# A change to a kernel

A Trainium2 kernel in raw Bass. Each change is traced through the code before it is run; then its result is given, and at the end why.

## The inputs

The reference program's inputs, by name, type and shape:

~~~text
x: float32 [128, 128, 256]
adj: int32 [128, 128, 128]
L0_gnn_weight: float32 [3, 256, 256]
L0_gnn_w_ih: float32 [768, 256]
L0_gnn_w_hh: float32 [768, 256]
L0_gnn_b_ih: float32 [768]
L0_gnn_b_hh: float32 [768]
L1_gnn_W: float32 [256, 256]
L1_gnn_a: float32 [1, 512]
~~~

## The kernel

This version passes the check below. Parts that the changes do not touch are left out, as marked.

~~~python
from contextlib import ExitStack
import concourse.bass as bass
from concourse import mybir
F32 = mybir.dt.float32
F32R = mybir.dt.float32r
F16 = mybir.dt.float16
I32 = mybir.dt.int32
ALU = mybir.AluOpType
ACT = mybir.ActivationFunctionType
AX_X = mybir.AxisListType.X
AX_XY = mybir.AxisListType.XY
AX_XYZ = mybir.AxisListType.XYZ
P = 128
D = 256
KC = D // P
GROUP = 4
T = GROUP * P
LAYERS = 3
# ... lines 19 to 22 left out
HSCALE = 2048.0
NSCALE = 16.0
VSCALE = 16.0
PSCALE = 16384.0
WTOP = 16384.0
ONE_BIT = 8388609.0
TINY = 1e-20
# ... lines 30 to 107 stand in the diff
    return p * 4 + 2 * a + c + 1
def per_graph(p, a, b):
    return p * 8 + 4 * a + b + 1
def per_gate(p, a, layer, c):
    return p * 12 + 4 * layer + 2 * a + c + 1
def per_later_layer(p, a, layer, c):
    return p * 8 + 4 * (layer - 1) + 2 * a + c + 1
def per_load(p):
    return p * 16 + 16
def wait_reached(engine, semaphore, count):
    if not (isinstance(count, int) and count < 1):
        engine.wait_ge(semaphore, count)
def graph_blocks(nc, x, adj, weight, w_ih, w_hh, b_ih, b_hh, att_w, att_a, out):
    graphs = x.shape[0]
    pairs = graphs // (2 * GROUP)
    assert x.shape[1:] == (P, D) and weight.shape[0] == LAYERS and graphs == pairs * 2 * GROUP
    ctx = ExitStack()
    with ctx:
        def sb(name, shape, dtype):
            return ctx.enter_context(nc.sbuf_tensor(name, shape, dtype))
        def sem(name):
            return ctx.enter_context(nc.semaphore(name))
        ident = sb("ident", [P, P], F32)
        wi_hi = sb("wi_hi", [P, LAYERS, KC, 3 * D], F16)
        wi_lo = sb("wi_lo", [P, LAYERS, KC, 3 * D], F16)
        wh_hi = sb("wh_hi", [P, KC, 3 * D], F16)
        wh_lo = sb("wh_lo", [P, KC, 3 * D], F16)
# ... lines 135 to 146 left out
        quarter, per_d, eps, minus_half = (consts[:, i, :] for i in range(4))
        def both(name, shape, dtype):
            return [sb(f"{name}{a}", shape, dtype) for a in range(2)]
# ... lines 150 to 160 stand in the diff
        def bank(name):
            return ctx.enter_context(nc.psum_tensor(name, [P, 512], F32))
        nb_bank, t_bank = bank("nb_bank"), bank("t_bank")
# ... lines 164 to 167 left out
        x_in_loaded = [sem(f"x_in_loaded{a}") for a in range(2)]
        adj_in_loaded = [sem(f"adj_in_loaded{a}") for a in range(2)]
        relu_gnn_ready, first_h_hi_ready = sem("relu_gnn_ready"), sem("first_h_hi_ready")
        adj_s_ready, first_h_lo_ready = sem("adj_s_ready"), sem("first_h_lo_ready")
# ... lines 172 to 181 stand in the diff
        def dram_group(view, index):
            return view[bass.ds(index, 1)].rearrange("n t b d -> (n t) b d")
        def exists(p):
            return not isinstance(p, int) or 0 <= p < pairs
        def load_gnn(sp, p, a):
            index = sp.snap(p * 2 + a)
            wait_reached(sp, relu_gnn_ready, per_group(p - 1, a))
            sp.dma_start(x_in[a][:], dram_group(x_v, index)).then_inc(x_in_loaded[a], 16)
            wait_reached(sp, adj_s_ready, per_group(p - 1, a))
            sp.dma_start(adj_in[a][:], dram_group(adj_v, index)).then_inc(adj_in_loaded[a], 16)
        def statistics(kind, source):
            for b in range(GROUP):
                last = nc.vector.bn_stats(stats[kind][:, b, :], source[:, b, :])
            last.then_inc(stats_ready[kind], 1)
        def stats_gnn(dve, p, a):
            dve.wait_ge(x_in_loaded[a], per_load(p))
            wait_reached(dve, ln_step["gnn"], (per_group(p, a) - 1) * LN_STEPS)
            statistics("gnn", x_in[a])
            dve.wait_ge(adj_in_loaded[a], per_load(p))
            wait_reached(dve, nb_done, per_gate(p - 1, a, 2, 1))
            nc.vector.tensor_scalar(adj_s[a][:], adj_in[a][:], 0.0, NSCALE / HSCALE, ALU.not_equal,
                                    ALU.mult).then_inc(adj_s_ready, 1)
# ... lines 204 to 211 stand in the diff
            for b in range(GROUP):
# ... lines 213 to 227 stand in the diff
            base = (per_group(p, a) - 1) * LN_STEPS
            st = stats[kind]
            total, gap, m2, gap2, gap2_4, m2_d, var, rstd, scaled, shift, var_eps = ln[kind]
            step = ln_step[kind]
            pool.wait_ge(stats_ready[kind], per_group(p, a))
            wait_reached(pool, last_read, per_group(p, a) - 1)
            nc.gpsimd.tensor_tensor(total, st[:, :, 1], st[:, :, 4], ALU.add).then_inc(step, 1)
# ... lines 235 to 247 left out
            pool.wait_ge(step, base + 8)
            nc.gpsimd.tensor_tensor(rstd, var_eps, minus_half, ALU.pow).then_inc(step, 1)
            pool.wait_ge(step, base + 9)
            nc.gpsimd.tensor_tensor(shift, scaled, rstd, ALU.mult).then_inc(step, 1)
        def products(bank_ap, terms, start=True, stop=True):
            todo = [m for w_hi, w_lo, d_hi, d_lo in terms for m in ((w_hi, d_hi), (w_hi, d_lo), (w_lo, d_hi))]
            for i, (w, d) in enumerate(todo):
# ... lines 255 to 296 stand in the diff
                                    ALU.subtract).then_inc(nb_lo_ready, 1)
        with ExitStack() as setup:
            def tmp(name, shape, dtype=F32):
                return setup.enter_context(nc.sbuf_tensor(name, shape, dtype))
            raw_ih = tmp("raw_ih", [P, GATES, D])
            raw_hh = tmp("raw_hh", [P, GATES, D])
            raw_w = tmp("raw_w", [P, LAYERS, KC, D])
# ... lines 304 to 326 left out
            COLS = (slice(0, 2 * D), slice(2 * D, 3 * D))
# ... lines 328 to 337 left out
            def setup_order(fill, side):
                for n, (what, where, which) in enumerate(fills):
                    fill(n, what, where, which)
                    if n == transposed - 1 and "peaks" in side:
                        side["peaks"]()
                    for stage, *group in SETUP_SIDE.get(n, ()):
                        if stage in side:
                            side[stage](0, *group)
# ... lines 346 to 359 left out
            with nc.Block() as block:
                @block.sync
                def _(sp):
                    ih_v = w_ih.rearrange("(c p) e -> p c e", p=P)
                    for half in range(2):
                        sp.dma_start(raw_ih[:, 3 * half:3 * half + 3], ih_v[:, 3 * half:3 * half + 3]).then_inc(
                            loaded["ih_tail" if half else "ih"], 16)
                    sp.dma_start(raw_w[:], weight.rearrange("l (c p) e -> p l c e", p=P)).then_inc(loaded["w"], 16)
                    sp.dma_start(raw_hh[:], w_hh.rearrange("(c p) e -> p c e", p=P)).then_inc(loaded["hh"], 16)
# ... lines 369 to 374 stand in the diff
                        sp.dma_start(bih[:], b_ih.rearrange("(c p) -> p c", p=P)).then_inc(loaded["bih"], 16)
                        sp.dma_start(bhh[:], b_hh.rearrange("(c p) -> p c", p=P)).then_inc(loaded["bhh"], 16)
                @block.gpsimd
                def _(pool):
                    nc.gpsimd.memset(ident[:], 0.0).then_inc(ident_ready, 1)
                    nc.gpsimd.memset(quarter, 0.25)
                    nc.gpsimd.memset(per_d, 1.0 / D)
# ... lines 382 to 389 left out
                def _(pe):
                    def fill(n, what, where, which):
# ... lines 392 to 415 left out
                        elif what == "att":
                            for j in range(KC):
                                last = nc.tensor.transpose(bank[:, j * P:(j + 1) * P],
                                                           raw_att[:, j, where * P:(where + 1) * P], ident[:])
                        elif what == "col":
                            for i in range(2):
                                for j in range(KC):
                                    last = nc.tensor.matmul(bank[:, i * D:(i + 1) * D],
                                                            att_col[:, i, j:j + 1].broadcast_to([P, P]),
                                                            raw_att[:, j, :], start=(j == 0), stop=(j == KC - 1))
                        else:
                            layer, k = where
                            cols = COLS[which]
                            pe.wait_ge(bank_read, transposed)
                            last = products(bank[:, 0:cols.stop - cols.start],
                                            [(w_hi[:, layer, e, k * P:(k + 1) * P], w_lo[:, layer, e, k * P:(k + 1) * P],
# ... lines 432 to 439 stand in the diff
                        if which[0] == "peak":
                            return
                        if n == transposed + 1:
                            act.wait_ge(scale_step, SCALED)
                        hi, _, scale = split_target(*which)
                        act.wait_ge(bank_full, n + 1)
# ... lines 446 to 452 stand in the diff
                    def peak(i, raw, axis, *whats):
                        for what in whats:
                            dve.wait_ge(loaded[what], 16)
# ... lines 456 to 485 left out
                    def fill(n, *which):
# ... lines 487 to 490 left out
                        hi, lo, scale = split_target(*which)
# ... lines 492 to 495 left out
                        hi = hi.bitcast(F32) if hi.dtype == F32R else hi
                        nc.vector.scalar_tensor_tensor(lo, banks[n % len(banks)][:, 0:lo.shape[-1]], scale, hi,
                                                       ALU.mult, ALU.subtract).then_inc(bank_read, 1)
                    def reduce_peaks():
                        peak(0, raw_ih, AX_XY, "ih", "ih_tail")
                        peak(1, raw_w, AX_XYZ, "w")
                        peak(2, raw_hh, AX_XY, "hh")
                        peak(3, raw_att, AX_XY, "att").then_inc(peaks_ready, 1)
# ... lines 504 to 510 stand in the diff
                    nc.vector.tensor_tensor(b_rz[:], bih[:, 0:4], bhh[:, 0:4], ALU.add).then_inc(bias_step, 1)
                    dve.wait_ge(bias_step, 1)
# ... lines 513 to 518 stand in the diff
        s12 = both("s12", [P, GROUP, 2], F32)
        row_scale = both("row_scale", [P, GROUP], F32)
        relu_att = sb("relu_att", [P, GROUP, D], F32)
        dot_terms = sb("dot_terms", [P, GROUP, 2, D], F32)
        vt_hi = sb("vt_hi", [P, KC, T], F16)
        vt_lo = sb("vt_lo", [P, KC, T], F16)
        hn_b = [sb(f"hn_b{c}", [P, T], F32) for c in range(2)]
# ... lines 526 to 528 left out
        n_out = [sb(f"n_out{c}", [P, T], F32) for c in range(2)]
        diff = [sb(f"diff{c}", [P, T], F32) for c in range(2)]
# ... lines 531 to 541 left out
        def after_gates(p):
            return isinstance(p, int) and p == pairs - 1
        def scores_bank(p, a):
            return hn_bank if after_gates(p) and a == 1 else s_bank
        def gather_bank(p, half):
            return r_bank if after_gates(p) and half == 1 else s_bank
        def attend_bank(p, half):
            return (z_bank, nb_bank)[half] if after_gates(p) else w_bank
# ... lines 550 to 563 stand in the diff
        rn_ready, n_pre_ready, diff_ready, zdiff_ready, h_ready = (sem("rn_ready"), sem("n_pre_ready"),
                                                                   sem("diff_ready"), sem("zdiff_ready"),
                                                                   sem("h_ready"))
        ht_lo_ready = sem("ht_lo_ready")
        u_lo_ready, vt_lo_ready, pt_lo_ready = sem("u_lo_ready"), sem("vt_lo_ready"), sem("pt_lo_ready")
        dots_ready = sem("dots_ready")
# ... lines 570 to 572 left out
        inv_ready, row_scale_ready, out_ready = sem("inv_ready"), sem("row_scale_ready"), sem("out_ready")
# ... lines 574 to 581 left out
        def all_pairs(engine, gate, side):
            for stage, *which in HEAD:
                if stage in side:
                    side[stage](0, *which)
            slots(0, gate, side)
            with engine.Fori(1, pairs - 1) as p:
                slots(p, gate, side)
            slots(pairs - 1, gate, side)
            for stage, *which in TAIL:
                if stage in side:
                    side[stage](pairs - 1, *which)
        with nc.Block() as block:
            @block.sync
            def _(sp):
# ... lines 596 to 622 stand in the diff
            def _(pe):
                def gate(p, a, layer, name, c):
# ... lines 625 to 637 stand in the diff
                        products(hn_bank[:], from_h).then_inc(hn_done, 1)
                    elif name == "r":
                        wait_reached(pe, tanh_r_ready, n - 1)
                        products(r_bank[:], from_h, stop=False)
                        if c == 0:
                            pe.wait_ge(nb_lo_ready, per_gate(p, a, layer, 1))
                        products(r_bank[:], from_nb, start=False).then_inc(r_done, 1)
                    elif name == "in":
                        wait_reached(pe, n_pre_ready, n - 1)
                        products(in_bank[:], from_nb).then_inc(in_done, 1)
                    else:
                        wait_reached(pe, tanh_z_ready, n - 1)
# ... lines 650 to 670 stand in the diff
                        pe.wait_ge(hn_ready, per_gate(p, 1, LAYERS - 1, 1))
                    else:
                        wait_reached(pe, vt_lo_ready, per_chunk(p, a, 0) - 1)
                    for b in range(GROUP):
                        last = nc.tensor.transpose(scores_bank(p, a)[:, b * P:(b + 1) * P],
                                                   s12[a][:, b, 1:2].broadcast_to([P, P]), ident[:])
                    last.then_inc(s2_done, 1)
                def probs_transpose(p, a):
                    pe.wait_ge(prob_ready, per_group(p, a))
                    for b in range(GROUP):
                        last = nc.tensor.transpose(s_bank[:, b * P:(b + 1) * P], prob[:, b, :], ident[:])
                    last.then_inc(probs_t_done, 1)
                def gather(p, a, half):
# ... lines 684 to 692 left out
                    for k in range(KC):
                        for i in range(2):
                            b = 2 * half + i
                            target = gather_bank(p, half)[:, (2 * k + i) * P:(2 * k + i + 1) * P]
                            cols = slice(k * P, (k + 1) * P)
                            last = products(target, [(u_hi[a][:, b, cols], u_lo[a][:, b, cols],
                                                      pt_hi[:, b, :], pt_lo[:, b, :])])
                    last.then_inc(gather_done, 1)
                def attend(p, a, half):
                    n = per_chunk(p, a, half)
                    pe.wait_ge(vt_lo_ready, n)
                    if after_gates(p) and a == 0:
                        pe.wait_ge(tanh_z_ready, per_gate(p, 1, LAYERS - 1, 1))
                        pe.wait_ge(nb_lo_ready, per_gate(p, 1, LAYERS - 1, 1))
                    else:
                        wait_reached(pe, out_ready, n - 2 if after_gates(p) else n - 1)
                    for i in range(2):
                        nodes = slice((2 * half + i) * P, (2 * half + i + 1) * P)
                        last = products(attend_bank(p, half)[:, i * D:(i + 1) * D],
                                        [(vt_hi[:, k, nodes], vt_lo[:, k, nodes], wa_hi[:, k, :], wa_lo[:, k, :])
# ... lines 713 to 719 stand in the diff
            def _(act):
                def gate(p, a, layer, name, c):
                    n = per_gate(p, a, layer, c)
                    if name == "hn":
                        act.wait_ge(hn_done, n)
# ... lines 725 to 727 left out
                    elif name == "r":
                        act.wait_ge(r_done, n)
                        wait_reached(act, rn_ready, n - 2)
                        nc.scalar.activation(tanh_r[c][:], r_bank[:], ACT.Tanh, bias=b_rz[:, c:c + 1],
                                             scale=down_half).then_inc(tanh_r_ready, 1)
                    elif name == "z":
                        act.wait_ge(n_pre_ready, n)
                        wait_reached(act, h_ready, n - 2)
                        nc.scalar.activation(n_out[c][:], n_pre[c][:], ACT.Tanh,
                                             bias=bih[:, 4 + c:5 + c]).then_inc(n_ready, 1)
                        act.wait_ge(z_done, n)
                        wait_reached(act, zdiff_ready, n - 2)
                        nc.scalar.activation(tanh_z[c][:], z_bank[:], ACT.Tanh, bias=b_rz[:, 2 + c:3 + c],
# ... lines 741 to 747 stand in the diff
                    wait_reached(act, dots_ready, per_group(p, a) - 1)
                    act.wait_ge(ln_step["att"], per_group(p, a) * LN_STEPS)
                    norm("att", x_res[a], relu_att, relu_att_ready)
                def split_att(p, a):
# ... lines 752 to 761 stand in the diff
                    for b in range(GROUP):
                        last = nc.scalar.activation(prob[:, b, :], score[:, b, :], ACT.Exp,
                                                    bias=minus_max[:, b:b + 1], accum_out=row_sum[:, b:b + 1])
                    last.then_inc(prob_ready, 1)
                def probs_transpose(p, a):
                    act.wait_ge(probs_t_done, per_group(p, a))
                    wait_reached(act, gather_done, per_chunk(p, a, 0) - 1)
                    nc.scalar.activation(pt_hi[:].rearrange("p b t -> p (b t)"), s_bank[:], ACT.Copy,
                                         scale=PSCALE).then_inc(pt_hi_ready, 1)
                def gather(p, a, half):
                    act.wait_ge(gather_done, per_chunk(p, a, half))
                    wait_reached(act, attend_done, per_chunk(p, a, 0) - 1)
                    nc.scalar.activation(vt_hi[:, :, 2 * P * half:2 * P * (half + 1)],
                                         gather_bank(p, half)[:].rearrange("p (k t) -> p k t", k=KC), ACT.Copy,
# ... lines 776 to 782 stand in the diff
            @block.vector
            def _(dve):
                def gate(p, a, layer, name, c):
                    n = per_gate(p, a, layer, c)
                    if name == "r":
# ... lines 788 to 790 left out
                        nc.vector.scalar_tensor_tensor(n_pre[c][:], tanh_r[c][:], 1.0, hn_b[c][:], ALU.add,
                                                       ALU.mult).then_inc(rn_ready, 1)
                    elif name == "in":
                        dve.wait_ge(rn_ready, n)
                        dve.wait_ge(in_done, n)
                        nc.vector.scalar_tensor_tensor(n_pre[c][:], in_bank[:], down_gate, n_pre[c][:], ALU.mult,
                                                       ALU.add).then_inc(n_pre_ready, 1)
                def update(p, a, layer, c):
# ... lines 799 to 805 stand in the diff
                                                   ALU.mult).then_inc(zdiff_ready, 1)
                    dve.wait_ge(zdiff_ready, n)
                    nc.vector.scalar_tensor_tensor(ht[a][:, c, :], diff[c][:], 0.5, n_out[c][:], ALU.mult,
                                                   ALU.add).then_inc(h_ready, 1)
# ... lines 810 to 825 stand in the diff
                    part = x_res[a][:, :, c * P:(c + 1) * P]
                    nc.vector.tensor_tensor(part, part, t_bank[:].rearrange("p (b t) -> p b t", b=GROUP),
                                            ALU.add).then_inc(x1_ready, 1)
                def split_att(p, a):
                    dve.wait_ge(u_hi_ready, per_group(p, a))
                    wait_reached(dve, gather_done, per_chunk(p, 0, 0) - 1)
                    nc.vector.scalar_tensor_tensor(u_lo[a][:], relu_att[:], HSCALE, u_hi[a][:], ALU.mult,
                                                   ALU.subtract).then_inc(u_lo_ready, 1)
                def dots(p, a, half):
                    for b in (2 * half, 2 * half + 1):
                        for i in range(2):
                            last = nc.vector.tensor_tensor_reduce(dot_terms[:, b, i, :], relu_att[:, b, :],
# ... lines 838 to 841 left out
                def scores(p, a):
# ... lines 843 to 874 left out
                def gather(p, a, half):
                    dve.wait_ge(vt_hi_ready, per_chunk(p, a, half))
                    part = slice(2 * P * half, 2 * P * (half + 1))
                    nc.vector.scalar_tensor_tensor(vt_lo[:, :, part],
                                                   gather_bank(p, half)[:].rearrange("p (k t) -> p k t", k=KC),
                                                   VSCALE / (HSCALE * PSCALE), vt_hi[:, :, part],
                                                   ALU.mult, ALU.subtract).then_inc(vt_lo_ready, 1)
# ... lines 882 to 904 stand in the diff
        "L1_gnn_a"]
def kernel(**inputs):
# ... lines 907 to 920 left out
~~~

## The check

Each version is built for the chip and then run in the instruction-level simulator with its race detector on. The run must end, and the outputs must be finite and agree with the reference within bounds. A version can fail by a data race, a semaphore race, a deadlock, NaN or inf, wrong values, a read of memory that it has not written, or a refusal by the build. The simulator fills memory that was never written with NaN and refuses most reads of bytes that still belong to an earlier tile.

## Change 1, to the kernel above

~~~diff
--- before.py
+++ after.py
@@ -30,78 +30,72 @@
 STEPS = ("hn0", "r0", "in0", "z0", "hn1", "r1", "in1", "z1")
 SIDE = {
     (0, 0): [("residual", 1, 0, -1), ("update", 1, 2, 1, -1)],
-    (0, 1): [("first_transpose", 1, 0, 0)],
+    (0, 1): [("load_gnn", 0, 1)],
     (0, 2): [("neighbours", 1, 0, 0, 0)],
     (0, 3): [("residual", 1, 1, -1), ("split_att", 0, -1)],
-    (0, 4): [("first_transpose", 1, 1, 0), ("update", 0, 0, 0, 0)],
+    (0, 4): [("update", 0, 0, 0, 0), ("split_state", 0, 1, 0, 0), ("transpose", 0, 1, 0, 0)],
     (0, 5): [("neighbours", 1, 0, 1, 0), ("dots", 0, 0, -1)],
     (0, 6): [("stats_att", 1, -1)],
     (0, 7): [("dots", 0, 1, -1)],
-    (1, 0): [("update", 0, 0, 1, 0)],
-    (1, 1): [("transpose", 0, 1, 0, 0)],
-    (1, 2): [("split_state", 0, 1, 0, 0), ("apply_att", 1, -1)],
-    (1, 3): [("transpose", 0, 1, 1, 0)],
-    (1, 4): [("update", 1, 0, 0, 0), ("neighbours", 0, 1, 0, 0)],
-    (1, 5): [("split_state", 0, 1, 1, 0)],
-    (1, 6): [("neighbours", 0, 1, 1, 0)],
+    (1, 0): [("update", 0, 0, 1, 0), ("split_state", 0, 1, 1, 0), ("transpose", 0, 1, 1, 0)],
+    (1, 2): [("neighbours", 0, 1, 0, 0), ("apply_att", 1, -1), ("load_gnn", 1, 1)],
+    (1, 4): [("update", 1, 0, 0, 0), ("split_state", 1, 1, 0, 0), ("transpose", 1, 1, 0, 0)],
+    (1, 5): [("neighbours", 0, 1, 1, 0)],
     (1, 7): [("split_att", 1, -1)],
-    (2, 0): [("update", 1, 0, 1, 0)],
-    (2, 1): [("transpose", 1, 1, 0, 0), ("scores", 0, -1)],
-    (2, 2): [("split_state", 1, 1, 0, 0)],
+    (2, 0): [("update", 1, 0, 1, 0), ("split_state", 1, 1, 1, 0), ("transpose", 1, 1, 1, 0)],
+    (2, 1): [("scores", 0, -1)],
+    (2, 2): [("neighbours", 1, 1, 0, 0)],
     (2, 3): [("softmax", 0, -1)],
-    (2, 4): [("update", 0, 1, 0, 0), ("split_state", 1, 1, 1, 0), ("neighbours", 1, 1, 0, 0)],
-    (2, 5): [("transpose", 1, 1, 1, 0)],
+    (2, 4): [("update", 0, 1, 0, 0), ("split_state", 0, 2, 0, 0), ("transpose", 0, 2, 0, 0)],
+    (2, 5): [("neighbours", 1, 1, 1, 0)],
     (2, 6): [("probs_transpose", 0, -1)],
-    (2, 7): [("neighbours", 1, 1, 1, 0)],
-    (3, 0): [("update", 0, 1, 1, 0)],
-    (3, 1): [("transpose", 0, 2, 0, 0), ("gather", 0, 0, -1)],
-    (3, 2): [("split_state", 0, 2, 0, 0), ("dots", 1, 0, -1)],
-    (3, 3): [("transpose", 0, 2, 1, 0), ("gather", 0, 1, -1)],
-    (3, 4): [("update", 1, 1, 0, 0), ("neighbours", 0, 2, 0, 0), ("dots", 1, 1, -1)],
-    (3, 5): [("split_state", 0, 2, 1, 0), ("attend", 0, 0, -1)],
-    (3, 6): [("neighbours", 0, 2, 1, 0)],
+    (3, 0): [("update", 0, 1, 1, 0), ("split_state", 0, 2, 1, 0), ("transpose", 0, 2, 1, 0)],
+    (3, 1): [("gather", 0, 0, -1)],
+    (3, 2): [("neighbours", 0, 2, 0, 0), ("dots", 1, 0, -1)],
+    (3, 3): [("gather", 0, 1, -1)],
+    (3, 4): [("update", 1, 1, 0, 0), ("split_state", 1, 2, 0, 0), ("transpose", 1, 2, 0, 0), ("dots", 1, 1, -1)],
+    (3, 5): [("attend", 0, 0, -1), ("neighbours", 0, 2, 1, 0)],
     (3, 7): [("attend", 0, 1, -1)],
-    (4, 0): [("update", 1, 1, 1, 0), ("scores", 1, -1)],
-    (4, 1): [("transpose", 1, 2, 0, 0)],
-    (4, 2): [("split_state", 1, 2, 0, 0), ("softmax", 1, -1)],
-    (4, 3): [("transpose", 1, 2, 1, 0), ("stats_gnn", 0, 1)],
-    (4, 4): [("update", 0, 2, 0, 0), ("neighbours", 1, 2, 0, 0)],
-    (4, 5): [("probs_transpose", 1, -1), ("split_state", 1, 2, 1, 0), ("apply_gnn", 0, 1)],
-    (4, 6): [("neighbours", 1, 2, 1, 0), ("split_gnn", 0, 1)],
+    (4, 0): [("update", 1, 1, 1, 0), ("split_state", 1, 2, 1, 0), ("transpose", 1, 2, 1, 0), ("scores", 1, -1),
+             ("load_att", 0, 0), ("store", 0, -1)],
+    (4, 2): [("neighbours", 1, 2, 0, 0), ("softmax", 1, -1)],
+    (4, 3): [("stats_gnn", 0, 1)],
+    (4, 4): [("update", 0, 2, 0, 0)],
+    (4, 5): [("probs_transpose", 1, -1), ("apply_gnn", 0, 1), ("neighbours", 1, 2, 1, 0)],
+    (4, 6): [("split_gnn", 0, 1), ("first_transpose", 0, 0, 1), ("first_transpose", 0, 1, 1)],
     (4, 7): [("gather", 1, 0, -1)],
     (5, 0): [("residual", 0, 0, 0), ("update", 0, 2, 1, 0)],
-    (5, 1): [("first_transpose", 0, 0, 1), ("gather", 1, 1, -1)],
+    (5, 1): [("gather", 1, 1, -1)],
     (5, 2): [("attend", 1, 0, -1), ("neighbours", 0, 0, 0, 1), ("stats_gnn", 1, 1)],
-    (5, 3): [("residual", 0, 1, 0), ("attend", 1, 1, -1)],
-    (5, 4): [("first_transpose", 0, 1, 1), ("update", 1, 2, 0, 0)],
+    (5, 3): [("residual", 0, 1, 0), ("attend", 1, 1, -1), ("load_att", 1, 0), ("store", 1, -1)],
+    (5, 4): [("update", 1, 2, 0, 0)],
     (5, 5): [("neighbours", 0, 0, 1, 1), ("stats_att", 0, 0)],
     (5, 6): [("apply_gnn", 1, 1)],
-    (5, 7): [("split_gnn", 1, 1), ("apply_att", 0, 0)],
+    (5, 7): [("split_gnn", 1, 1), ("first_transpose", 1, 0, 1), ("first_transpose", 1, 1, 1), ("apply_att", 0, 0)],
 }
 SETUP_SIDE = {
     9: [("stats_gnn", 0)],
     14: [("apply_gnn", 0)],
-    18: [("split_gnn", 0)],
+    18: [("split_gnn", 0), ("first_transpose", 0, 0), ("first_transpose", 0, 1)],
     20: [("stats_gnn", 1)],
-    23: [("first_transpose", 0, 0)],
     24: [("neighbours", 0, 0)],
-    26: [("first_transpose", 0, 1)],
     28: [("neighbours", 0, 1)],
 }
-HEAD = [("apply_gnn", 1), ("split_gnn", 1)]
+HEAD = [("apply_gnn", 1), ("split_gnn", 1), ("first_transpose", 1, 0),
+        ("first_transpose", 1, 1)]
 LAST_SLOT_SIDE = {
     (5, 0): [("residual", 0, 0, 0), ("update", 0, 2, 1, 0)],
     (5, 1): [("gather", 1, 1, -1), ("attend", 1, 0, -1)],
     (5, 2): [("residual", 0, 1, 0), ("stats_att", 0, 0)],
-    (5, 3): [("attend", 1, 1, -1)],
+    (5, 3): [("attend", 1, 1, -1), ("load_att", 1, 0), ("store", 1, -1)],
     (5, 4): [("update", 1, 2, 0, 0), ("apply_att", 0, 0)],
     (5, 5): [("split_att", 0, 0)],
 }
 TAIL = [("update", 1, 2, 1), ("residual", 1, 0), ("residual", 1, 1), ("stats_att", 1), ("dots", 0, 0),
         ("dots", 0, 1), ("scores", 0), ("apply_att", 1), ("split_att", 1), ("softmax", 0), ("dots", 1, 0),
         ("dots", 1, 1), ("probs_transpose", 0), ("scores", 1), ("gather", 0, 0), ("gather", 0, 1),
-        ("softmax", 1), ("attend", 0, 0), ("probs_transpose", 1), ("attend", 0, 1), ("gather", 1, 0),
-        ("gather", 1, 1), ("attend", 1, 0), ("attend", 1, 1)]
+        ("softmax", 1), ("attend", 0, 0), ("probs_transpose", 1), ("attend", 0, 1), ("store", 0), ("gather", 1, 0),
+        ("gather", 1, 1), ("attend", 1, 0), ("attend", 1, 1), ("store", 1)]
 def per_group(p, a):
     return p * 2 + a + 1
 def per_chunk(p, a, c):
@@ -150,11 +144,9 @@
         x_in = both("x_in", [P, GROUP, D], F32)
         adj_in = both("adj_in", [P, GROUP, P], I32)
         adj_s = both("adj_s", [P, GROUP, P], F16)
-        h_hi = both("h_hi", [P, KC, GROUP, P], F16)
-        h_lo = both("h_lo", [P, KC, GROUP, P], F16)
+        h_s = both("h_s", [P, KC, 2, GROUP, P], F16)
         ht = both("ht", [P, KC, T], F32)
-        ht_hi = [both(f"ht_hi{q}_", [P, KC, T], F16) for q in range(2)]
-        ht_lo = [both(f"ht_lo{q}_", [P, KC, T], F16) for q in range(2)]
+        ht_s = [both(f"ht_s{q}_", [P, KC, 2, T], F16) for q in range(2)]
         nb_hi = both("nb_hi", [P, KC, T], F16)
         nb_lo = both("nb_lo", [P, KC, T], F16)
         relu_gnn = sb("relu_gnn", [P, GROUP, D], F32)
@@ -172,10 +164,9 @@
         stats_ready = {k: sem(f"stats_{k}_ready") for k in KINDS}
         ln_step = {k: sem(f"ln_step_{k}") for k in KINDS}
         LN_STEPS = 10
-        first_ht_hi_ready, nb_hi_ready = sem("first_ht_hi_ready"), sem("nb_hi_ready")
-        first_ht_lo_ready, nb_lo_ready = sem("first_ht_lo_ready"), sem("nb_lo_ready")
-        h_lo_ready, x1_ready = sem("h_lo_ready"), sem("x1_ready")
-        nb_done, first_t_done = sem("nb_done"), sem("first_t_done")
+        nb_hi_ready, nb_lo_ready, nb_done, x1_ready = sem("nb_hi_ready"), sem("nb_lo_ready"), sem("nb_done"), sem("x1_ready")
+        first_ht_landed = [[sem(f"first_ht_landed{a}{c}") for c in range(KC)] for a in range(2)]
+        h_landed = [[[sem(f"h_landed{layer}{a}{c}") for c in range(KC)] for a in range(2)] for layer in range(1, LAYERS)]
         x_v = x.rearrange("(n b) t d -> n t b d", b=GROUP)
         out_v = out.rearrange("(n b) t d -> n t b d", b=GROUP)
         adj_v = adj.rearrange("(n b) s t -> n s b t", b=GROUP)
@@ -204,8 +195,8 @@
         def split_gnn(dve, p, a):
             dve.wait_ge(first_h_hi_ready, per_group(p, a))
             for c in range(KC):
-                last = nc.vector.scalar_tensor_tensor(h_lo[a][:, c], relu_gnn[:, :, c * P:(c + 1) * P], HSCALE,
-                                                      h_hi[a][:, c], ALU.mult, ALU.subtract)
+                last = nc.vector.scalar_tensor_tensor(h_s[a][:, c, 1], relu_gnn[:, :, c * P:(c + 1) * P], HSCALE,
+                                                      h_s[a][:, c, 0], ALU.mult, ALU.subtract)
             last.then_inc(first_h_lo_ready, 1)
         def norm(kind, source, target, ready):
             rstd, shift = ln[kind][7], ln[kind][9]
@@ -213,15 +204,15 @@
                 last = nc.scalar.activation(target[:, b, :], source[:, b, :], ACT.Relu,
                                             bias=shift[:, b:b + 1], scale=rstd[:, b:b + 1])
             last.then_inc(ready, 1)
+        z_done, ht_ready, sp_step = sem("z_done"), sem("ht_ready"), sem("sp_step")
         def apply_gnn(act, p, a):
-            wait_reached(act, first_t_done, per_chunk(p, a, 0) - 1)
             wait_reached(act, first_h_lo_ready, per_group(p, a) - 1)
             act.wait_ge(ln_step["gnn"], per_group(p, a) * LN_STEPS)
             norm("gnn", x_in[a], relu_gnn, relu_gnn_ready)
             wait_reached(act, nb_done, per_gate(p - 1, a, 2, 1))
             act.wait_ge(relu_gnn_ready, per_group(p, a))
             for c in range(KC):
-                last = nc.scalar.activation(h_hi[a][:, c], relu_gnn[:, :, c * P:(c + 1) * P], ACT.Copy,
+                last = nc.scalar.activation(h_s[a][:, c, 0], relu_gnn[:, :, c * P:(c + 1) * P], ACT.Copy,
                                             scale=HSCALE)
             last.then_inc(first_h_hi_ready, 1)
         def norm_factors(pool, kind, p, a, last_read):
@@ -255,42 +246,30 @@
                 last = nc.tensor.matmul(bank_ap, w, d, start=start and i == 0,
                                         stop=stop and i == len(todo) - 1)
             return last
-        def group_transposes(source, blocks):
-            for b in range(GROUP):
-                last = nc.tensor.transpose(t_bank[:, b * P:(b + 1) * P], blocks(source, b), ident[:])
-            return last
-        def first_transpose_pe(pe, p, a, c):
-            pe.wait_ge(relu_gnn_ready, per_group(p, a))
-            wait_reached(pe, first_ht_lo_ready, per_chunk(p, a, c) - 1)
-            wait_reached(pe, x1_ready, per_chunk(p - 1, a, c))
-            group_transposes(relu_gnn, lambda s, b: s[:, b, c * P:(c + 1) * P]).then_inc(first_t_done, 1)
         def neighbours_pe(pe, p, a, layer, c):
             n = per_gate(p, a, layer, c)
             if layer == 0:
                 pe.wait_ge(first_h_lo_ready, per_group(p, a))
                 pe.wait_ge(adj_s_ready, per_group(p, a))
             else:
-                pe.wait_ge(h_lo_ready, per_later_layer(p, a, layer, c))
+                pe.wait_ge(h_landed[layer - 1][a][c], per_load(p))
             wait_reached(pe, nb_lo_ready, n - 1)
             for b in range(GROUP):
                 block_ap = nb_bank[:, b * P:(b + 1) * P]
-                nc.tensor.matmul(block_ap, h_hi[a][:, c, b, :], adj_s[a][:, b, :], start=True, stop=False)
-                last = nc.tensor.matmul(block_ap, h_lo[a][:, c, b, :], adj_s[a][:, b, :],
+                nc.tensor.matmul(block_ap, h_s[a][:, c, 0, b, :], adj_s[a][:, b, :], start=True, stop=False)
+                last = nc.tensor.matmul(block_ap, h_s[a][:, c, 1, b, :], adj_s[a][:, b, :],
                                         start=False, stop=True)
             last.then_inc(nb_done, 1)
-        def first_transpose_act(act, p, a, c):
-            act.wait_ge(first_t_done, per_chunk(p, a, c))
-            nc.scalar.activation(ht[a][:, c, :], t_bank[:], ACT.Copy)
-            nc.scalar.activation(ht_hi[0][a][:, c, :], t_bank[:], ACT.Copy,
-                                 scale=HSCALE).then_inc(first_ht_hi_ready, 1)
+        def first_transpose_sp(sp, p, a, c):
+            sp.wait_ge(first_h_lo_ready, per_group(p, a))
+            sp.sem_inc(sp_step, 1)
+            wait_reached(sp, z_done, per_gate(p - 1, a, LAYERS - 1, KC - 1))
+            sp.sem_inc(sp_step, 1)
+            sp.dma_start_transpose(ht_s[0][a][:, c].rearrange("p s (b t) -> p (s b) t", b=GROUP),
+                                   h_s[a][:, c].rearrange("p s b t -> p (s b t)")).then_inc(first_ht_landed[a][c], 16)
         def neighbours_act(act, p, a, layer, c):
             act.wait_ge(nb_done, per_gate(p, a, layer, c))
             nc.scalar.activation(nb_hi[a][:, c, :], nb_bank[:], ACT.Copy).then_inc(nb_hi_ready, 1)
-        def low_part(lo, whole, hi, ready):
-            nc.vector.scalar_tensor_tensor(lo, whole, HSCALE, hi, ALU.mult, ALU.subtract).then_inc(ready, 1)
-        def first_transpose_dve(dve, p, a, c):
-            dve.wait_ge(first_ht_hi_ready, per_chunk(p, a, c))
-            low_part(ht_lo[0][a][:, c, :], t_bank[:], ht_hi[0][a][:, c, :], first_ht_lo_ready)
         def neighbours_dve(dve, p, a, layer, c):
             dve.wait_ge(nb_hi_ready, per_gate(p, a, layer, c))
             nc.vector.tensor_tensor(nb_lo[a][:, c, :], nb_bank[:], nb_hi[a][:, c, :],
@@ -369,6 +348,8 @@
                     sp.dma_start(raw_att[:], att_w.rearrange("(c p) f -> p c f", p=P)).then_inc(loaded["att"], 16)
                     load_gnn(sp, 0, 0)
                     load_gnn(sp, 0, 1)
+                    setup_order(lambda *fill: None, {
+                        "first_transpose": lambda *which: first_transpose_sp(sp, *which)})
                     with nc.allow_non_contiguous_dma(reason="small vectors, once"):
                         sp.dma_start(att_col[:], att_a.rearrange("o (w k p) -> p (o w) k", w=2, p=P)).then_inc(
                             loaded["col"], 16)
@@ -432,8 +413,7 @@
                                               ih_hi[:, e, cols], ih_lo[:, e, cols]) for e in range(KC)])
                         last.then_inc(bank_full, 1)
                     pe.wait_ge(ident_ready, 3)
-                    setup_order(fill, {"first_transpose": lambda *which: first_transpose_pe(pe, *which),
-                                       "neighbours": lambda p, a, c: neighbours_pe(pe, p, a, 0, c)})
+                    setup_order(fill, {"neighbours": lambda p, a, c: neighbours_pe(pe, p, a, 0, c)})
                 @block.scalar
                 def _(act):
                     def fill(n, *which):
@@ -446,7 +426,6 @@
                         nc.scalar.activation(hi, banks[n % len(banks)][:, 0:hi.shape[-1]], ACT.Copy,
                                              scale=scale).then_inc(hi_ready, 1)
                     setup_order(fill, {"apply_gnn": lambda p, a: apply_gnn(act, p, a),
-                                       "first_transpose": lambda *which: first_transpose_act(act, *which),
                                        "neighbours": lambda p, a, c: neighbours_act(act, p, a, 0, c)})
                 @block.vector
                 def _(dve):
@@ -504,7 +483,6 @@
                     setup_order(fill, {"peaks": reduce_peaks,
                                        "stats_gnn": lambda p, a: stats_gnn(dve, p, a),
                                        "split_gnn": lambda p, a: split_gnn(dve, p, a),
-                                       "first_transpose": lambda *which: first_transpose_dve(dve, *which),
                                        "neighbours": lambda p, a, c: neighbours_dve(dve, p, a, 0, c)})
                     for what in ("bih", "bhh"):
                         dve.wait_ge(loaded[what], 16)
@@ -513,6 +491,7 @@
                     nc.vector.tensor_scalar(b_rz[:], b_rz[:], 0.5, None, ALU.mult)
                     nc.vector.tensor_scalar(b_hn[:], bhh[:, 4:6], 0.5, None, ALU.mult)
         x_res = both("x_res", [P, GROUP, D], F32)
+        x_out = both("x_out", [P, GROUP, D], F32)
         adj_att = both("adj_att", [P, GROUP, P], I32)
         u_hi = both("u_hi", [P, GROUP, D], F16)
         u_lo = both("u_lo", [P, GROUP, D], F16)
@@ -550,14 +529,13 @@
         x_res_loaded = [sem(f"x_res_loaded{a}") for a in range(2)]
         adj_att_loaded = [sem(f"adj_att_loaded{a}") for a in range(2)]
         out_stored = [sem(f"out_stored{a}") for a in range(2)]
-        hn_done, r_done, in_done, z_done = sem("hn_done"), sem("r_done"), sem("in_done"), sem("z_done")
-        t_done, res_t_done = sem("t_done"), sem("res_t_done")
+        hn_done, r_done, in_done = sem("hn_done"), sem("r_done"), sem("in_done")
+        res_t_done = sem("res_t_done")
         gather_done, s2_done, probs_t_done, attend_done = (sem("gather_done"), sem("s2_done"), sem("probs_t_done"),
                                                        sem("attend_done"))
         hn_ready, tanh_r_ready, n_ready, tanh_z_ready = (sem("hn_ready"), sem("tanh_r_ready"), sem("n_ready"),
                                                          sem("tanh_z_ready"))
         ht_hi_ready = sem("ht_hi_ready")
-        h_hi_ready = sem("h_hi_ready")
         relu_att_ready = sem("relu_att_ready")
         u_hi_ready, vt_hi_ready, prob_ready, pt_hi_ready = (sem("u_hi_ready"), sem("vt_hi_ready"),
                                                              sem("prob_ready"), sem("pt_hi_ready"))
@@ -596,27 +574,22 @@
                 def store(p, a):
                     index = sp.snap(p * 2 + a)
                     sp.wait_ge(out_ready, per_chunk(p, a, 1))
-                    sp.dma_start(dram_group(out_v, index), x_res[a][:]).then_inc(out_stored[a], 16)
+                    sp.dma_start(dram_group(out_v, index), x_out[a][:]).then_inc(out_stored[a], 16)
                 def load_att(p, a):
                     index = sp.snap(p * 2 + a)
-                    wait_reached(sp, out_stored[a], per_load(p - 1))
+                    wait_reached(sp, out_ready, per_chunk(p - 1, a, 1))
                     sp.dma_start(x_res[a][:], dram_group(x_v, index)).then_inc(x_res_loaded[a], 16)
                     wait_reached(sp, mask_ready, per_group(p - 1, a))
                     sp.dma_start(adj_att[a][:], dram_group(adj_v, index)).then_inc(adj_att_loaded[a], 16)
-                def pair(p):
-                    for a in range(2):
-                        if exists(p + 1):
-                            load_gnn(sp, p + 1, a)
-                    for a in range(2):
-                        if exists(p - 1):
-                            store(p - 1, a)
-                        load_att(p, a)
-                pair(0)
-                with sp.Fori(1, pairs - 1) as p:
-                    pair(p)
-                pair(pairs - 1)
-                for a in range(2):
-                    store(pairs - 1, a)
+                def transpose(p, a, layer, c):
+                    sp.wait_ge(ht_lo_ready, per_later_layer(p, a, layer, c))
+                    sp.sem_inc(sp_step, 1)
+                    sp.dma_start_transpose(h_s[a][:, c].rearrange("p s b t -> p (s b) t"),
+                                           ht_s[layer % 2][a][:, c].rearrange("p s t -> p (s t)")).then_inc(
+                                               h_landed[layer - 1][a][c], 16)
+                all_pairs(sp, lambda *step: None, {
+                    "load_gnn": lambda p, a: load_gnn(sp, p, a), "store": store, "load_att": load_att,
+                    "transpose": transpose, "first_transpose": lambda *which: first_transpose_sp(sp, *which)})
                 for a in range(2):
                     sp.wait_ge(out_stored[a], per_load(pairs - 1))
             @block.tensor
@@ -625,13 +598,14 @@
                     n = per_gate(p, a, layer, c)
                     row = {"hn": 4, "r": 0, "in": 4, "z": 2}[name] + c
                     cols = slice(row * P, (row + 1) * P)
-                    from_h = [(wh_hi[:, k, cols], wh_lo[:, k, cols], ht_hi[layer % 2][a][:, k, :],
-                               ht_lo[layer % 2][a][:, k, :]) for k in range(KC)]
+                    from_h = [(wh_hi[:, k, cols], wh_lo[:, k, cols], ht_s[layer % 2][a][:, k, 0, :],
+                               ht_s[layer % 2][a][:, k, 1, :]) for k in range(KC)]
                     from_nb = [(wi_hi[:, layer, k, cols], wi_lo[:, layer, k, cols], nb_hi[a][:, k, :],
                                 nb_lo[a][:, k, :]) for k in range(KC)]
                     if name == "hn":
                         if c == 0 and layer == 0:
-                            pe.wait_ge(first_ht_lo_ready, per_chunk(p, a, 1))
+                            for k in range(KC):
+                                pe.wait_ge(first_ht_landed[a][k], per_load(p))
                         elif c == 0:
                             pe.wait_ge(ht_lo_ready, per_later_layer(p, a, layer, 1))
                         wait_reached(pe, hn_ready, n - 1)
@@ -650,21 +624,12 @@
                         products(z_bank[:], from_h + from_nb).then_inc(z_done, 1)
                 def columns_of(source, b):
                     return source[:, b * P:(b + 1) * P]
-                def transpose(p, a, layer, c):
-                    pe.wait_ge(h_ready, per_gate(p, a, layer - 1, c))
-                    wait_reached(pe, h_lo_ready, per_later_layer(p, a, layer, c) - 1)
-                    if layer == 1 and a == 0 and c == 0:
-                        pe.wait_ge(first_ht_lo_ready, per_chunk(p, 1, 1))
-                    group_transposes(ht[a][:, c, :], columns_of).then_inc(t_done, 1)
                 def residual(p, a, c):
                     pe.wait_ge(h_ready, per_gate(p, a, LAYERS - 1, c))
                     wait_reached(pe, x1_ready, per_chunk(p, a, c) - 1)
-                    if a == 0 and c == 0:
-                        pe.wait_ge(h_lo_ready, per_later_layer(p, 1, 2, 1))
-                    if exists(p + 1) and (a, c) != (0, 0):
-                        before = (0, 0) if a == 0 else ((0, 1) if c == 0 else (1, 0))
-                        pe.wait_ge(first_ht_lo_ready, per_chunk(p + 1, *before))
-                    group_transposes(ht[a][:, c, :], columns_of).then_inc(res_t_done, 1)
+                    for b in range(GROUP):
+                        last = nc.tensor.transpose(t_bank[:, b * P:(b + 1) * P], ht[a][:, c, b * P:(b + 1) * P], ident[:])
+                    last.then_inc(res_t_done, 1)
                 def scores(p, a):
                     pe.wait_ge(dots_ready, per_group(p, a))
                     if after_gates(p) and a == 1:
@@ -713,7 +678,6 @@
                                          for k in range(KC)])
                     last.then_inc(attend_done, 1)
                 all_pairs(pe, gate, {
-                    "first_transpose": lambda *which: first_transpose_pe(pe, *which), "transpose": transpose,
                     "residual": residual, "neighbours": lambda *which: neighbours_pe(pe, *which), "gather": gather,
                     "scores": scores, "probs_transpose": probs_transpose, "attend": attend})
             @block.scalar
@@ -741,7 +705,7 @@
                                              scale=down_half).then_inc(tanh_z_ready, 1)
                 def split_state(p, a, layer, c):
                     act.wait_ge(h_ready, per_gate(p, a, layer - 1, c))
-                    nc.scalar.activation(ht_hi[layer % 2][a][:, c, :], ht[a][:, c, :],
+                    nc.scalar.activation(ht_s[layer % 2][a][:, c, 0, :], ht[a][:, c, :],
                                          ACT.Copy, scale=HSCALE).then_inc(ht_hi_ready, 1)
                 def apply_att(p, a):
                     wait_reached(act, u_lo_ready, per_group(p, a) - 1)
@@ -752,10 +716,6 @@
                     wait_reached(act, gather_done, per_chunk(p, 0, 0) - 1)
                     act.wait_ge(relu_att_ready, per_group(p, a))
                     nc.scalar.activation(u_hi[a][:], relu_att[:], ACT.Copy, scale=HSCALE).then_inc(u_hi_ready, 1)
-                def transpose(p, a, layer, c):
-                    act.wait_ge(t_done, per_later_layer(p, a, layer, c))
-                    nc.scalar.activation(h_hi[a][:, c].rearrange("p b t -> p (b t)"), t_bank[:], ACT.Copy,
-                                         scale=HSCALE).then_inc(h_hi_ready, 1)
                 def softmax(p, a):
                     act.wait_ge(minus_max_ready, per_group(p, a))
                     wait_reached(act, probs_t_done, per_group(p, a) - 1)
@@ -776,7 +736,6 @@
                                          scale=VSCALE / (HSCALE * PSCALE)).then_inc(vt_hi_ready, 1)
                 all_pairs(act, gate, {
                     "apply_gnn": lambda p, a: apply_gnn(act, p, a), "apply_att": apply_att, "split_state": split_state,
-                    "first_transpose": lambda *which: first_transpose_act(act, *which), "transpose": transpose,
                     "neighbours": lambda *which: neighbours_act(act, *which), "split_att": split_att,
                     "gather": gather, "softmax": softmax,
                     "probs_transpose": probs_transpose})
@@ -799,7 +758,10 @@
                     n = per_gate(p, a, layer, c)
                     dve.wait_ge(n_ready, n)
                     wait_reached(dve, h_ready, n - 2)
-                    nc.vector.tensor_tensor(diff[c][:], ht[a][:, c, :], n_out[c][:], ALU.subtract).then_inc(diff_ready, 1)
+                    if layer == 0:
+                        dve.wait_ge(ht_ready, per_chunk(p, a, c))
+                    nc.vector.scalar_tensor_tensor(diff[c][:], ht[a][:, c, :], 1.0 / HSCALE if layer == 0 else 1.0,
+                                                   n_out[c][:], ALU.mult, ALU.subtract).then_inc(diff_ready, 1)
                     dve.wait_ge(diff_ready, n)
                     dve.wait_ge(tanh_z_ready, n)
                     nc.vector.scalar_tensor_tensor(diff[c][:], tanh_z[c][:], 1.0, diff[c][:], ALU.add,
@@ -810,16 +772,12 @@
                 def split_state(p, a, layer, c):
                     q = layer % 2
                     dve.wait_ge(ht_hi_ready, per_later_layer(p, a, layer, c))
-                    low_part(ht_lo[q][a][:, c, :], ht[a][:, c, :], ht_hi[q][a][:, c, :], ht_lo_ready)
+                    nc.vector.scalar_tensor_tensor(ht_s[q][a][:, c, 1, :], ht[a][:, c, :], HSCALE, ht_s[q][a][:, c, 0, :],
+                                                   ALU.mult, ALU.subtract).then_inc(ht_lo_ready, 1)
                 def stats_att(p, a):
                     dve.wait_ge(x1_ready, per_chunk(p, a, 1))
                     wait_reached(dve, ln_step["att"], (per_group(p, a) - 1) * LN_STEPS)
                     statistics("att", x_res[a])
-                def transpose(p, a, layer, c):
-                    dve.wait_ge(h_hi_ready, per_later_layer(p, a, layer, c))
-                    nc.vector.scalar_tensor_tensor(h_lo[a][:, c].rearrange("p b t -> p (b t)"), t_bank[:], HSCALE,
-                                                   h_hi[a][:, c].rearrange("p b t -> p (b t)"), ALU.mult,
-                                                   ALU.subtract).then_inc(h_lo_ready, 1)
                 def residual(p, a, c):
                     dve.wait_ge(x_res_loaded[a], per_load(p))
                     dve.wait_ge(res_t_done, per_chunk(p, a, c))
@@ -882,23 +840,31 @@
                 def attend(p, a, half):
                     dve.wait_ge(attend_done, per_chunk(p, a, half))
                     dve.wait_ge(row_scale_ready, per_group(p, a))
+                    wait_reached(dve, out_stored[a], per_load(p - 1))
                     for i in range(2):
                         b = 2 * half + i
                         last = nc.vector.scalar_tensor_tensor(
-                            x_res[a][:, b, :], attend_bank(p, half)[:, i * D:(i + 1) * D],
+                            x_out[a][:, b, :], attend_bank(p, half)[:, i * D:(i + 1) * D],
                             row_scale[a][:, b:b + 1], x_res[a][:, b, :], ALU.mult, ALU.add)
                     last.then_inc(out_ready, 1)
                 all_pairs(dve, gate, {
                     "stats_gnn": lambda p, a: stats_gnn(dve, p, a), "split_gnn": lambda p, a: split_gnn(dve, p, a),
                     "stats_att": stats_att,
                     "update": update, "split_state": split_state,
-                    "first_transpose": lambda *which: first_transpose_dve(dve, *which),
-                    "transpose": transpose, "residual": residual, "split_att": split_att, "dots": dots,
+                    "residual": residual, "split_att": split_att, "dots": dots,
                     "neighbours": lambda *which: neighbours_dve(dve, *which), "gather": gather, "scores": scores,
                     "probs_transpose": probs_transpose, "attend": attend})
             @block.gpsimd
             def _(pool):
+                def whole_state(p, a, c):
+                    pool.wait_ge(first_ht_landed[a][c], per_load(p))
+                    wait_reached(pool, res_t_done, per_chunk(p - 1, a, c))
+                    nc.gpsimd.tensor_tensor(ht[a][:, c, :], ht_s[0][a][:, c, 0, :], ht_s[0][a][:, c, 1, :],
+                                            ALU.add).then_inc(ht_ready, 1)
+                whole_state(0, 0, 0)
+                whole_state(0, 0, 1)
                 all_pairs(pool, lambda *step: None, {
+                    "first_transpose": whole_state,
                     "stats_gnn": lambda p, a: norm_factors(pool, "gnn", p, a, relu_gnn_ready),
                     "stats_att": lambda p, a: norm_factors(pool, "att", p, a, relu_att_ready)})
 _INS = ["x", "adj", "L0_gnn_weight", "L0_gnn_w_ih", "L0_gnn_w_hh", "L0_gnn_b_ih", "L0_gnn_b_hh", "L1_gnn_W",
~~~

### Trace

1. Inventory, in diff order.
 - Schedule tables: `transpose` and `split_state` move beside `update`; `load_gnn`, `load_att` and `store` become schedule entries, and the `first_transpose` entries move.
 - Buffers: `h_hi/h_lo` become `h_s[a]` [P,2,2,4,128] F16; `ht_hi/ht_lo` become `ht_s[q][a]` [P,2,2,512].
 - Semaphores: `first_ht_landed[a][c]`, `h_landed[layer-1][a][c]`, `ht_ready` and `sp_step` are new; `t_done`, `h_lo_ready`, `h_hi_ready` and the old first-transpose ones go.
 - `split_gnn`/`apply_gnn` write `h_s`; the PE/ACT/DVE first transposes go, replaced by `first_transpose_sp`.
 - `neighbours_pe` waits on `h_landed`. Setup SP gains two transposes before the small-vector loads.
 - `x_out` is added; `load_att` changes its wait and `store` its source; SP runs `all_pairs`.
 - `residual` loses waits; `update` scales by 1/HSCALE at layer 0; Pool gains `whole_state`.

2. Shape and operand of the transposes. The source `h_s[a][:, c]` is [128,1024] F16, eight 128x128 blocks; the destination is [128,8,128]. Block (s,b) is nodes by features and lands as features by nodes at `s, b*128+t`, exactly where `ht_s[...][:, k, s, :]` is read. The later direction has the same form. The Trainium skill's DMA page asks for HWDGE, 2-byte data, an SBUF destination and partitions in multiples of 16; all hold. Each c slice begins 2048 bytes into its tensor. Every transpose issues from SP, so there is one stream.

3. Scale. Could `ht` carry the wrong factor? Pool writes hi+lo, which is 2048*h. Layer 0 update computes `ht * 1/HSCALE - n_out`, then writes plain h back. Layers 1 and 2 use 1.0, and residual reads only layer 2. Consistent. Pool's operands are F16 SBUF to F32 SBUF, with no PSUM.

4. Counts. `per_later_layer(0,0,1,0)=1` at (0,4), then 2 at (1,0), 3 at (1,4), 4 at (2,0), 5 at (2,4), 6 at (3,0), 7 at (3,4), 8 at (4,0). ACT, DVE and SP take that order. Neighbours run (1,0,*), (0,1,*), (1,1,*), (0,2,*), (1,2,*), then next (0,0,*): nb_done 3,4,5,6,7,8,9,10,11,12,13,14. This matches `per_gate`. Each landed semaphore gets one +16 a pair: 16, 32, 48, matching `per_load`, and a second DMA on it is issued only after the first was consumed.

5. Do transposes overwrite `h_s[a][:,c]` while it is in use? SP waits `ht_lo_ready(p,a,1,c)`, behind h_ready of layer 0, behind tanh_z and z_done. PE's z read both nb chunks, so both layer-0 neighbours ran, and hn waited both `first_ht_landed[a][k]`, so the first DMAs had finished reading. Layer 2 repeats this through `h_landed[0]`. Next pair's `apply_gnn` waits `nb_done(p-1,a,2,1)`, which followed both layer-2 landings. Closed.

6. Does `first_transpose_sp` overwrite `ht_s[0][a]` early? It waits `z_done per_gate(p-1,a,2,1)`: p=0 gives -2 for a=0, skipped; p=1 gives 10. That is the last PE read of layer 2. The layer-2 transpose that reads the same buffer had landed before PE's neighbours. Pool's read of it was consumed by update through `ht_ready`, before `split_state` of layer 2. Ordered.

7. Does `whole_state` overwrite `ht` early? It waits `res_t_done per_chunk(p-1,a,c)`, and that transpose waited for `h_ready` of layer 2, so DVE and earlier ACT reads are behind it. `ht_ready` is incremented in order (0,0),(0,1),(1,0),(1,1), counts 1 to 4, matching `per_chunk`. The first two explicit calls cover pair 0, group 0; HEAD covers group 1.

8. Can Pool block the ring? At (4,6) it waits for residuals issued by PE at (5,0) and (5,3). Meanwhile `stats_gnn(1,1)` is queued behind. Its consumer on ACT is `apply_gnn` at (5,6), and PE up to (5,3) needs nothing from it. At (5,7) Pool waits for residual (1,*) at the next (0,0)/(0,3), and then `stats_att` at (0,6). The update at (0,4) needs group 0 only, already counted. No cycle.

9. Can SP block? At (4,6) it waits for z1 of slot (4,7), which needs no SP work. At (5,7) it waits z1 of slot 5, likewise free. `load_att(0,0)` at (4,0) waits the attend issued at (3,7); residual needs it only at (5,0). `load_att(1,0)` and `store(1,-1)` at (5,3) follow attend(1,1,-1). The last slot keeps these, while +1 entries have to drop out by the left-out `slots` code, as they already did for other stages.

10. `x_out`: attend for pair p waits `out_stored[a]` per_load(p-1). For p=1 that is 16, from store(0,0) at (4,0) of pair 1, before TAIL or the next pair's (3,5). The x_res reload waits `out_ready` chunk 1, after DVE's last reading. TAIL stores follow their attends, and the final wait covers them. Growth is 8 KiB; the total cannot be fully formed from printed lines.

11. `relu_gnn`: removed `first_t_done` guarded a PE read that no longer exists; the DVE read is guarded by `first_h_lo_ready per_group-1`. `t_bank` now has only residual users in the main part, guarded by `x1_ready per_chunk-1`. `sp_step` is never waited on in the printed code, so its increments race with nothing.

12. Setup. SP waits `first_h_lo_ready` 1 before issuing the `col`, `bih` and `bhh` loads. DVE raises it only after fill 18. If the `col` fill is at 18 or earlier, PE would wait on a load stuck behind that. The fills list is left out, so this cannot be decided; biases are waited for only after DVE's whole setup order, which is safe.

13. Forecast. The riskiest new access is the DMA writing `ht_s[0][a]` across pairs, closed by the `z_done` wait together with `h_landed`. No printed line leaves an access open. The residual risks are the setup order of `col` (a hang) and a builder limit on the transpose patterns. A pass is expected.

Verdict before the run: it passes the check (chance of passing: 70 in 100).

### Result

The version passed the check. It also gave the right result on a Trainium2 chip.

## Why change 1 passed

A near version failed with a data race:

~~~text
RaceCondition: Single-core race (core 0)
READ(x_res0) without proper synchronization with prior op WRITE(x_res0) that updates x_res_loaded0 to 32, but this READ only waited on x_res_loaded0 >= 16. The prior op is SDMA packets on HWDGE queue of SP (qSPDynamicHW) engines 0,1,2,3,4,5,6,7,8,9,10,11,12,13,14,15 (#32 on engine 0).
Prior Instruction I-566 :  SP DMACopy out=[dt.float32@x_res0_set:[[1024, 128], [256, 4], [1, 256]]] in=[dt.float32@in_x_dram_set:[[256, 128], [32768, 4], [1, 256]]] queue=qSPDynamicHW mode=Copy oob_is_err=True cce_op=AluOpType.bypass single_packet=False ant_dge_precooked=True  update:S[x_res_loaded0]+=16
[cut]
~~~

From that version to this one:

~~~diff
--- before.py
+++ after.py
@@ -82,5 +82,5 @@
     28: [("neighbours", 0, 1)],
 }
-HEAD = [("load_att", 0), ("load_att", 1), ("apply_gnn", 1), ("split_gnn", 1), ("first_transpose", 1, 0),
+HEAD = [("apply_gnn", 1), ("split_gnn", 1), ("first_transpose", 1, 0),
         ("first_transpose", 1, 1)]
 LAST_SLOT_SIDE = {
@@ -205,7 +205,5 @@
                                             bias=shift[:, b:b + 1], scale=rstd[:, b:b + 1])
             last.then_inc(ready, 1)
-        z_done, ht_ready = sem("z_done"), sem("ht_ready")
-        def wait_last_gate(engine, p, a):
-            wait_reached(engine, z_done, per_gate(p, a, LAYERS - 1, KC - 1))
+        z_done, ht_ready, sp_step = sem("z_done"), sem("ht_ready"), sem("sp_step")
         def apply_gnn(act, p, a):
             wait_reached(act, first_h_lo_ready, per_group(p, a) - 1)
@@ -265,6 +263,7 @@
         def first_transpose_sp(sp, p, a, c):
             sp.wait_ge(first_h_lo_ready, per_group(p, a))
-            wait_reached(sp, nb_done, per_gate(p - 1, a, 2, 1))
-            wait_last_gate(sp, p - 1, a)
+            sp.sem_inc(sp_step, 1)
+            wait_reached(sp, z_done, per_gate(p - 1, a, LAYERS - 1, KC - 1))
+            sp.sem_inc(sp_step, 1)
             sp.dma_start_transpose(ht_s[0][a][:, c].rearrange("p s (b t) -> p (s b) t", b=GROUP),
                                    h_s[a][:, c].rearrange("p s b t -> p (s b t)")).then_inc(first_ht_landed[a][c], 16)
@@ -585,5 +584,5 @@
                 def transpose(p, a, layer, c):
                     sp.wait_ge(ht_lo_ready, per_later_layer(p, a, layer, c))
-                    sp.wait_ge(nb_done, per_gate(p, a, layer - 1, 1))
+                    sp.sem_inc(sp_step, 1)
                     sp.dma_start_transpose(h_s[a][:, c].rearrange("p s b t -> p (s b) t"),
                                            ht_s[layer % 2][a][:, c].rearrange("p s t -> p (s t)")).then_inc(
~~~

The place that could most easily have broken is the number of times `x_res` is loaded. The DVE's `residual` waits `dve.wait_ge(x_res_loaded[a], per_load(p))`, which is 16 for pair 0 and 32 for pair 1. That threshold is right only if exactly one `load_att(p, a)` is issued per pair. In the passing version `HEAD` has no `load_att`. The only entries are `("load_att", 0, 0)` at (4, 0) and `("load_att", 1, 0)` at (5, 3), so the counts run 16, 32, and so on.

The near version's `HEAD` also began with `("load_att", 0), ("load_att", 1)`, so pair 0 loaded each buffer twice. The second load at (4, 0) was held by no wait of its own: `per_chunk(-1, 0, 1)` is -2, and `wait_reached` skips it. It raised `x_res_loaded0` to 32 while the reader waited for 16. The message says exactly this: a WRITE to `x_res0` "updates x_res_loaded0 to 32", a READ "only waited on x_res_loaded0 >= 16". The reader is likely the DVE's `residual` of pair 0; the reading instruction is cut.

The deciding rule comes from the code and the message: of the loads on its semaphore, a wait covers only those its count includes. Later reloads are ordered by `wait_reached(sp, out_ready, per_chunk(p - 1, a, 1))`.

The trace in hindsight. The forecast was right. Steps 9 and 10 came nearest to the deciding place: they put the loads at (4,0) and (5,3) and closed the reload with `out_ready`. Neither counted `x_res_loaded` against `per_load(p)` nor noted that `HEAD` holds no load, which is what the near version got wrong.

Step 2 is false in "Each c slice begins 2048 bytes into its tensor": slice 0 begins at byte 0 and slice 1 at 2048.

Steps 9, 10 and 12 rested on left-out lines: `slots`, the space total and the fills list. The pass settles the setup order of `col`, the space, and whether the build accepts the transpose patterns. The chip run gave the right result too.

To carry over. When loads move between a prologue list and a per-pair schedule, count how many times each buffer is loaded for pair 0 and compare the semaphore total with the reader's threshold. Check too whether the load's own guard is skipped for the first pair.
